# A change to a kernel

A Trainium2 kernel in Tile for eight cores. Each change is traced through the code before it is run; then its result is given, and at the end why.

## The inputs

From the reference program:

~~~python
kernel_name = 'mk_cond_seq_d2_seqx_r8_4e9589'
~~~

The reference program's inputs, by name, type and shape, before any split over the cores:

~~~text
x: bfloat16 [16, 128, 144]
cond_1152: bfloat16 [16, 144]
L0_cond_w_adaln: bfloat16 [144, 864]
L0_cond_b_adaln: bfloat16 [864]
L0_cond_w_qkv: bfloat16 [144, 432]
L0_cond_b_qkv: bfloat16 [432]
L0_cond_w_proj: bfloat16 [144, 144]
L0_cond_b_proj: bfloat16 [144]
L0_cond_w_gate: bfloat16 [144, 4]
L0_cond_w1: bfloat16 [4, 144, 576]
L0_cond_b1: bfloat16 [4, 576]
L0_cond_w2: bfloat16 [4, 576, 144]
L0_cond_b2: bfloat16 [4, 144]
L1_cond_ln1_w: bfloat16 [144]
L1_cond_ln1_b: bfloat16 [144]
L1_cond_wq: bfloat16 [144, 144]
L1_cond_wk: bfloat16 [144, 144]
L1_cond_wv: bfloat16 [144, 144]
L1_cond_wo: bfloat16 [144, 144]
L1_cond_wo_b: bfloat16 [144]
L1_cond_ln2_w: bfloat16 [144]
L1_cond_ln2_b: bfloat16 [144]
L1_cond_fc1_w: bfloat16 [144, 576]
L1_cond_fc1_b: bfloat16 [576]
L1_cond_fc2_w: bfloat16 [576, 144]
L1_cond_fc2_b: bfloat16 [144]
L1_cond_ada_w: bfloat16 [144, 864]
L1_cond_ada_b: bfloat16 [864]
~~~

## The kernel

This version passes the check below.

~~~python
import itertools
import concourse.bass as bass
from concourse import mybir
from concourse.masks import make_identity
F32 = mybir.dt.float32
HF = mybir.dt.float16
BF16 = mybir.dt.bfloat16
U32 = mybir.dt.uint32
I32 = mybir.dt.int32
AF = mybir.ActivationFunctionType
OP = mybir.AluOpType
AX = mybir.AxisListType
C = 144
HC = 72
T = 128
NH = 16
HD = 9
NB = 2
def input_shard_spec():
    return {
        "x": (("core_a", "core_b", "hbm"), None, None),
        "cond_1152": (("core_a", "core_b", "hbm"), None),
    }
def ap_of(ap, dims, extra=0):
    return bass.AP(tensor=ap.tensor, offset=ap.offset + extra, ap=[list(ap.ap[0])] + [list(d) for d in dims])
def kernel(tc, ins, outs):
    nc = tc.nc
    x = ins["x"][:]
    cond = ins["cond_1152"][:]
    out = outs[0][:]
    I = {k: v[:] for k, v in ins.items()}
    with tc.sbuf_pool(name="const", bufs=1) as cp, tc.sbuf_pool(name="work", bufs=1) as wp_, tc.psum_pool(
        name="psum", bufs=1
    ) as pp:
        ctr = [0]
        BANKS = {"0": 4, "1": 2, "x": 1, "w": 1}
        def ps(tag, dtype=F32):
            tag = str(tag)
            return pp.tile([128, 512 if dtype == F32 else 1024], dtype, name=f"ps{tag}", tag=f"ps{tag}", bufs=BANKS[tag])
        def st(shape, dtype, name):
            return wp_.tile(shape, dtype, name=name, tag=name)
        phase = {"last": None, "insts": []}
        def order(inst, prev):
            tc.add_manual_dep(inst.ins, prev.ins.name,
                              mybir.DependencyInfo(mybir.DependencyClass.NoSync, mybir.DependencyReason.DATA), reason="act table order")
        def act_phase(set_name):
            p = nc.scalar.preload_act_table_set(set_name)
            for i in phase["insts"]:
                order(p, i)
            phase["insts"] = []
            phase["last"] = p
        def act_fn(o, i, f, **kw):
            r = nc.scalar.activation(o, i, f, **kw)
            order(r, phase["last"])
            phase["insts"].append(r)
            return r
        SET_EXP = "natural_log_exp_and_others"
        act_phase(SET_EXP)
        cT = cp.tile([HC, NB, 2], BF16, name="cT")
        xin = cp.tile([128, NB, C], BF16, name="xin")
        nc.sync.dma_start(out=cT[:], in_=cond.rearrange("b (k p) -> p b k", p=HC), allow_slow_non_contiguous=True)
        nc.sync.dma_start(out=xin[:], in_=x.rearrange("b t c -> t b c"))
        warm_src = cp.tile([128, 256], BF16, name="warm_src")
        nc.vector.memset(warm_src[:], 0.0)
        def warm(n, tag="w"):
            p = ps(tag)
            for _ in range(n):
                nc.tensor.matmul(p[:, 0:256], warm_src[:, 0:128], warm_src[:], start=True, stop=True)
        def load_w(name, cols, eng, w, bias=None, wtile=None, off=0):
            t = wtile if wtile is not None else cp.tile([HC + 1, 2, cols], BF16, name=name)
            n = w.shape[-1]
            eng.dma_start(out=t[0:HC, :, off:off + n], in_=w.rearrange("(k p) n -> p k n", p=HC))
            if bias is not None:
                eng.dma_start(out=t[HC:HC + 1, 1, off:off + n], in_=bias.unsqueeze(0))
            return t
        wada = [None, None]
        wada[0] = load_w("wada0", 6 * C, nc.sync, I["L0_cond_w_adaln"], I["L0_cond_b_adaln"])
        wqkv = [None, None]
        wqkv[0] = load_w("wqkv0", 3 * C, nc.sync, I["L0_cond_w_qkv"], I["L0_cond_b_qkv"])
        sT = cp.tile([HC + 1, 2, NB], HF, name="sT")
        nc.vector.memset(sT[:], 1.0)
        th = cp.tile([HC, NB, 2], F32, name="th")
        act_fn(th[:], cT[:], AF.Exp, scale=-1.0)
        ident = cp.tile([128, 128], HF, name="ident")
        make_identity(nc, ident[:])
        w2 = cp.tile([128, 4, 6, C], BF16, name="w2")
        nc.gpsimd.memset(w2[:, :, 4:6, :].bitcast(F32), 0.0)
        ones1 = cp.tile([128, 1], F32, name="ones1")
        nc.gpsimd.memset(ones1[:], 1.0)
        mhalf = cp.tile([128, 1], F32, name="mhalf")
        nc.gpsimd.memset(mhalf[:], -0.5)
        epst = []
        for L, e in ((0, 1e-6), (1, 1e-5)):
            t = cp.tile([128, 1], F32, name=f"eps{L}")
            nc.gpsimd.memset(t[:], e)
            epst.append(t)
        wqkp = [cp.tile([128, 2, 2 * NH, 32], BF16, name=f"wqkp{L}") for L in range(2)]
        nc.gpsimd.memset(wqkp[0][:].bitcast(F32), 0.0)
        def pad_qk(L, engs):
            for k in range(2):
                r = HC + (k if L == 0 else 0)
                f = engs[k].copy if engs[k] is nc.scalar else engs[k].tensor_copy
                f(wqkp[L][0:r, k, :, 0:HD], wqkv[L][0:r, k, 0:2 * C].rearrange("p (h d) -> p h d", d=HD))
        nident = cp.tile([128, 128], HF, name="nident")
        sel = cp.tile([128, 128], BF16, name="sel")
        nc.gpsimd.memset(sel[:], 0.0)
        nc.gpsimd.memset(sel[0:1, :], 1.0)
        eix = cp.tile([128, 4], F32, name="eix")
        nc.gpsimd.iota(eix[:], [[1, 4]], base=0, channel_multiplier=0, allow_small_or_imprecise_dtypes=True)
        hT, oT, vaug, lg8 = [], [], [], []
        for b in range(NB):
            t = cp.tile([128, 2, T], HF, name=f"hT{b}")
            nc.gpsimd.memset(t[64:128, :, :], 0.0)
            nc.gpsimd.memset(t[64:HC + 1, 1, :], 1.0)
            hT.append(t)
            t = cp.tile([HC + 1, 2, T], HF, name=f"oT{b}")
            nc.gpsimd.memset(t[64:HC + 1, 1, :], 1.0)
            oT.append(t)
            t = cp.tile([128, NH, HD + 1], HF, name=f"vaug{b}")
            nc.gpsimd.memset(t[:, :, HD:HD + 1], 1.0)
            vaug.append(t)
            t = cp.tile([128, 8], F32, name=f"lg8{b}")
            nc.gpsimd.memset(t[:], -3.0e38)
            lg8.append(t)
        nc.gpsimd.memset(wqkp[1][:].bitcast(F32), 0.0)
        nc.sync.dma_start(out=w2[:, :, 0:4, :].rearrange("p e j c -> p e (j c)"),
                          in_=I["L0_cond_w2"][:, 0:512, :].rearrange("e (p j) c -> p e (j c)", j=4))
        for o in range(2):
            nc.sync.dma_start(out=w2[64 * o:64 * o + 64, o::2, 4, :], in_=I["L0_cond_w2"][o::2, 512:576, :].rearrange("e p c -> p e c"))
        nc.sync.dma_start(out=w2[0:1, :, 5, :], in_=I["L0_cond_b2"].unsqueeze(0))
        wo = [None, None]
        wo[0] = load_w("wo0", C, nc.sync, I["L0_cond_w_proj"], I["L0_cond_b_proj"])
        wg = cp.tile([HC, 2, 4], BF16, name="wg")
        nc.sync.dma_start(out=wg[:], in_=I["L0_cond_w_gate"].rearrange("(k p) n -> p k n", p=HC))
        w1 = cp.tile([HC + 1, 2, 4, 576], BF16, name="w1")
        for k in range(2):
            nc.sync.dma_start(out=w1[0:HC, k], in_=I["L0_cond_w1"][:, k * HC:(k + 1) * HC, :].rearrange("e p h -> p e h"))
        nc.sync.dma_start(out=w1[HC:HC + 1, 1], in_=I["L0_cond_b1"].unsqueeze(0))
        w1r = cp.tile([HC + 1, 2, 4, 64], BF16, name="w1r")
        wada[1] = load_w("wada1", 6 * C, nc.sync, I["L1_cond_ada_w"], I["L1_cond_ada_b"])
        lnw = cp.tile([HC, 4, 2], BF16, name="lnw")
        for i, n in enumerate(["ln1_w", "ln1_b", "ln2_w", "ln2_b"]):
            nc.sync.dma_start(out=lnw[:, i, :], in_=I["L1_cond_" + n].rearrange("(k p) -> p k", p=HC), allow_slow_non_contiguous=True)
        def w1r_copy():
            for k in range(2):
                nc.gpsimd.tensor_copy(w1r[0:HC + k, k], w1[0:HC + k, k, :, 512:576])
        wqkv[1] = cp.tile([HC + 1, 2, 3 * C], BF16, name="wqkv1")
        for i, n in enumerate(["wq", "wk", "wv"]):
            load_w("wqkv1", 0, nc.sync, I["L1_cond_" + n], None, wqkv[1], i * C)
        wo[1] = load_w("wo1", C, nc.sync, I["L1_cond_wo"], I["L1_cond_wo_b"])
        fc1 = cp.tile([HC + 1, 2, 640], BF16, name="fc1")
        nc.gpsimd.memset(fc1[:, :, 576:640], 0.0)
        load_w("fc1", 640, nc.sync, I["L1_cond_fc1_w"], I["L1_cond_fc1_b"], fc1, 0)
        fc2 = cp.tile([128, 5, C], BF16, name="fc2")
        nc.gpsimd.memset(fc2[64:128, 4, :], 0.0)
        nc.sync.dma_start(out=fc2[:, 0:4, :], in_=I["L1_cond_fc2_w"][0:512].rearrange("(j p) c -> p j c", p=128))
        nc.sync.dma_start(out=fc2[0:64, 4, :], in_=I["L1_cond_fc2_w"][512:576])
        fb2 = cp.tile([128, C], BF16, name="fb2")
        nc.gpsimd.memset(fb2[:], 0.0)
        nc.sync.dma_start(out=fb2[0:1, :], in_=I["L1_cond_fc2_b"].unsqueeze(0))
        G = [[None] * NB for _ in range(2)]
        wog = [[None] * NB for _ in range(2)]
        AB = [cp.tile([HC, 4, 2, NB], F32, name=f"ab{L}") for L in range(2)]
        def cond_mod(L, ns=(0, 1), tag="x", now=True):
            p = ps(tag)
            ab = AB[L]
            mt = p[0:HC, 0:16].rearrange("p (v c b) -> p v c b", v=4, c=2)
            for n in ns:
                for vi, v in ((2 * n, 3 * n), (2 * n + 1, 3 * n + 1)):
                    for c in range(2):
                        col = v * C + c * HC
                        nc.tensor.matmul(mt[:, vi, c, :], wada[L][0:HC, 0, col:col + HC], sT[0:HC, 0, :], start=True, stop=False)
                        nc.tensor.matmul(mt[:, vi, c, :], wada[L][:, 1, col:col + HC], sT[:, 1, :], start=False, stop=True)
            def evac(pool=True):
                n0, n1 = ns[0], ns[-1] + 1
                mt2 = p[0:HC, 0:16].rearrange("p (n s cb) -> p n s cb", n=2, s=2)[:, n0:n1]
                abv = ab.rearrange("p (n s) c b -> p n s (c b)", s=2)[:, n0:n1]
                if L == 0 and n0 == 0:
                    nc.vector.tensor_copy(abv[:, :, 0], mt2[:, :, 0])
                    nc.vector.tensor_scalar(abv[:, :, 1], mt2[:, :, 1], 1.0, None, OP.add)
                else:
                    nc.scalar.copy(abv[:, :, 0], mt2[:, :, 0])
                    nc.scalar.activation(abv[:, :, 1], mt2[:, :, 1], AF.Identity, bias=ones1[0:HC])
                if L == 1 and pool:
                    cond_pool(ns)
            if now:
                evac()
            return evac
        def cond_pool(ns):
            ab = AB[1]
            for n in ns:
                lw = lnw[:, 2 * n, :].unsqueeze(2).to_broadcast([HC, 2, NB])
                lb = lnw[:, 2 * n + 1, :].unsqueeze(2).to_broadcast([HC, 2, NB])
                tmp = cp.tile([HC, 2, NB], F32, name=f"lnt{n}")
                nc.gpsimd.tensor_tensor(tmp[:], ab[:, 2 * n + 1], lb, OP.mult)
                nc.gpsimd.tensor_tensor(ab[:, 2 * n], ab[:, 2 * n], tmp[:], OP.add)
                nc.gpsimd.tensor_tensor(ab[:, 2 * n + 1], ab[:, 2 * n + 1], lw, OP.mult)
        def cond_gate(L, b, tag="x", now=True):
            p = ps(tag)
            lh0 = sT[0:HC, 0, b:b + 1].to_broadcast([HC, 128])
            lh1 = sT[:, 1, b:b + 1].to_broadcast([HC + 1, 128])
            for gi, v in enumerate([2, 5]):
                o = p[:, gi * C:(gi + 1) * C]
                nc.tensor.matmul(o, lh0, wada[L][0:HC, 0, v * C:(v + 1) * C], start=True, stop=False)
                nc.tensor.matmul(o, lh1, wada[L][:, 1, v * C:(v + 1) * C], start=False, stop=True)
            g = cp.tile([128, 2, C], F32, name=f"G{L}{b}")
            G[L][b] = g
            def evac(f=nc.scalar.copy):
                f(g[:].rearrange("p a c -> p (a c)"), p[:, 0:2 * C])
            if now:
                evac()
            return evac
        def gate_wo(L, b):
            wg_ = cp.tile([HC + 1, 2, C], HF, name=f"wog{L}{b}")
            for k in range(2):
                r = HC + k
                nc.gpsimd.tensor_tensor(wg_[0:r, k], wo[L][0:r, k], G[L][b][0:r, 0, :], OP.mult)
            wog[L][b] = wg_
        lnmv = [None] * NB
        lnrs = [None] * NB
        lnxn = [None] * NB
        lnp = [None] * NB
        xcur = [xin[:, b, :] for b in range(NB)]
        def ln_stats(b):
            stats = st([128, 6], F32, f"bst{b}")
            nc.vector.bn_stats(stats[:], xcur[b])
            mv = st([128, 2], F32, f"mv{b}")
            nc.vector.bn_aggr(mv[:], stats[:])
            lnmv[b] = mv
        def ln_rs_act(L, b):
            lv = st([128, 1], F32, f"lv{b}")
            rs = st([128, 1], F32, f"rs{b}")
            act_fn(lv[:], lnmv[b][:, 1:2], AF.Ln, bias=epst[L][:])
            act_fn(rs[:], lv[:], AF.Exp, scale=-0.5)
            lnrs[b] = rs
        def ln_rs(L, b):
            rs = st([128, 1], F32, f"rs{b}")
            ve = st([128, 1], F32, f"ve{b}")
            nc.vector.tensor_scalar(ve[:], lnmv[b][:, 1:2], 1e-6 if L == 0 else 1e-5, None, OP.add)
            nc.gpsimd.tensor_tensor(rs[:], ve[:], mhalf[:], OP.pow)
            lnrs[b] = rs
        def run(*gens):
            gens = list(gens)
            while gens:
                for g in list(gens):
                    try:
                        next(g)
                    except StopIteration:
                        gens.remove(g)
        def ln_gen(L, b):
            stats = st([128, 6], F32, f"bst{b}")
            nc.vector.bn_stats(stats[:], xcur[b])
            yield
            mv = st([128, 2], F32, f"mv{b}")
            nc.vector.bn_aggr(mv[:], stats[:])
            lnmv[b] = mv
            yield
            ln_rs(L, b)
            yield
        def ln_xn(b):
            xn = st([128, C], HF, f"xn{b}")
            nc.vector.tensor_scalar(xn[:], xcur[b], lnmv[b][:, 0:1], lnrs[b][:], OP.subtract, OP.mult)
            lnxn[b] = xn
        def ln_T(b):
            lnp[b] = []
            for c in range(2):
                p = ps(b, HF)
                nc.tensor.transpose(p[0:HC, 0:T], lnxn[b][:, c * HC:(c + 1) * HC], ident[:])
                lnp[b].append(p)
        def ln_mod(L, n, b, second="dve"):
            A, B = AB[L][:, 2 * n + 1], AB[L][:, 2 * n]
            for c in range(2):
                o, i, sc_, bi = hT[b][0:HC, c, :], lnp[b][c][0:HC, 0:T], A[:, c, b:b + 1], B[:, c, b:b + 1]
                if c == 1 and second == "act":
                    nc.scalar.activation(o, i, AF.Identity, scale=sc_, bias=bi)
                else:
                    nc.vector.tensor_scalar(o, i, sc_, bi, OP.mult, OP.add)
        qT = [None] * NB
        kT = [None] * NB
        sc = [None] * NB
        mx = [None] * NB
        pe = [None] * NB
        def k_split(L, b, lo, hi):
            dst = st([128, 4, T], HF, f"qk1{b}")
            for n, (p, eng) in enumerate(((ps(lo), nc.vector.tensor_copy), (ps(hi), nc.scalar.copy))):
                for g in range(2):
                    for k in range(2):
                        w = wqkp[L][:, k, NH + 8 * n + 4 * g:NH + 8 * n + 4 * g + 4, :].rearrange("p h d -> p (h d)")
                        nc.tensor.matmul(p[:, g * T:(g + 1) * T], w, hT[b][:, k, :], start=(k == 0), stop=(k == 1))
                eng(dst[:, 2 * n:2 * n + 2, :].rearrange("p g t -> p (g t)"), p[:, 0:2 * T])
            kT[b] = dst
        def qk(L, b, which, eng):
            dst = st([128, 4, T], HF, f"qk{which}{b}")
            p = ps(b)
            for k in range(2):
                for g in range(4):
                    w = wqkp[L][:, k, NH * which + 4 * g:NH * which + 4 * g + 4, :].rearrange("p h d -> p (h d)")
                    nc.tensor.matmul(p[:, g * T:(g + 1) * T], w, hT[b][:, k, :], start=(k == 0 and g == 0), stop=(k == 1), skip_group_check=True)
            d = dst[:].rearrange("p g t -> p (g t)")
            if eng == "act":
                nc.scalar.copy(d, p[:])
            else:
                nc.vector.tensor_copy(d, p[:])
            (qT if which == 0 else kT)[b] = dst
        vp = [None] * NB
        def v_evac(b):
            nc.scalar.copy(vaug[b][:, :, 0:HD], vp[b][:, 0:C].rearrange("p (h d) -> p h d", d=HD))
        def vproj(L, b, evac=True, tag=None):
            r1 = HC + 1 if L == 0 else HC
            p = ps(b if tag is None else tag)
            for k in range(2):
                r = HC if k == 0 else r1
                nc.tensor.matmul(p[:, 0:C], hT[b][0:r, k, :], wqkv[L][0:r, k, 2 * C:3 * C], start=(k == 0), stop=(k == 1))
            vp[b] = p
            if evac:
                v_evac(b)
        def s_alloc(b):
            sc[b] = [None] * 4
            mx[b] = st([128, 4, 4], HF, f"mx{b}")
            pe[b] = st([128, 4, 4 * T], HF, f"P{b}")
        def s_mm(b, rs, tag=None):
            for r in rs:
                sc[b][r] = ps(0 if b == 0 else (1, 1, "x", "w")[r])
            for g in range(4):
                for r in rs:
                    nc.tensor.matmul(sc[b][r][:, g * T:(g + 1) * T], qT[b][32 * r:32 * r + 32, g, :], kT[b][32 * r:32 * r + 32, g, :],
                                     start=True, stop=True)
        def s_max(b, r):
            nc.vector.tensor_reduce(mx[b][:, r, :], sc[b][r][:].rearrange("p (g k) -> p g k", k=T), AX.X, OP.max)
        def st_mm(b, rs, mid=None):
            for g in range(4):
                for r in rs:
                    nc.tensor.matmul(sc[b][r][:, g * T:(g + 1) * T], kT[b][32 * r:32 * r + 32, g, :], qT[b][32 * r:32 * r + 32, g, :],
                                     start=(g == 0), stop=False, skip_group_check=True)
            for r in rs:
                if mid is not None and r == rs[-1]:
                    mid()
                for g in range(4):
                    nc.tensor.matmul(sc[b][r][:, g * T:(g + 1) * T], mx[b][:, r, g:g + 1].to_broadcast([128, 128]), nident[:],
                                     start=False, stop=True, skip_group_check=True)
        def s_exp(b, r):
            act_fn(pe[b][:, r, :], sc[b][r][:], AF.Exp, scale=1.0 / 3.0)
        pvp = [None] * NB
        ot = [None] * NB
        t2 = [None] * NB
        prj = [None] * NB
        def pv(b):
            p = ps(b)
            for r in range(4):
                for g in range(4):
                    h = 4 * g + r
                    nc.tensor.matmul(p[:, h * 10:(h + 1) * 10], pe[b][:, r, g * T:(g + 1) * T], vaug[b][:, h, :], start=True, stop=True)
            pvp[b] = p
        def o_norm(b):
            for _ in o_norm_gen(b):
                pass
        def o_norm_gen(b):
            v = pvp[b][:, 0:160].rearrange("p (h d) -> p h d", d=10)
            rc = st([128, NH, 1], F32, f"rc{b}")
            nc.vector.reciprocal(rc[:], v[:, :, HD:HD + 1])
            yield
            o = st([128, NH, HD], HF, f"o{b}")
            nc.vector.tensor_tensor(o[:], v[:, :, 0:HD], rc[:].to_broadcast([128, NH, HD]), OP.mult)
            ot[b] = o
            yield
        def o_T(b):
            of = ot[b][:].rearrange("p h d -> p (h d)")
            p2 = ps(b, HF)
            for c in range(2):
                nc.tensor.transpose(p2[0:HC, c * T:(c + 1) * T], of[:, c * HC:(c + 1) * HC], ident[:])
            t2[b] = p2
        def o_evac(b, f=None):
            (f or nc.scalar.copy)(oT[b][0:HC].rearrange("p c t -> p (c t)"), t2[b][0:HC, 0:2 * T])
        def proj(L, b):
            p3 = ps(b)
            for k in range(2):
                r = HC + k
                nc.tensor.matmul(p3[:, 0:C], oT[b][0:r, k, :], wog[L][b][0:r, k, :], start=(k == 0), stop=(k == 1))
            prj[b] = p3
        def x1_add(L, b):
            x1 = st([128, C], F32, f"x1_{L}{b}")
            nc.vector.tensor_tensor(x1[:], xcur[b], prj[b][:, 0:C], OP.add)
            xcur[b] = x1[:]
        rp = [None] * NB
        cw = [None] * NB
        acc = [None] * NB
        hm = [None] * NB
        def router_mm(b):
            p = ps("x")
            for k in range(2):
                nc.tensor.matmul(p[:, 0:4], hT[b][0:HC, k, :], wg[:, k, :], start=(k == 0), stop=(k == 1))
            rp[b] = p
        def router(b):
            nc.vector.tensor_copy(lg8[b][:, 0:4], rp[b][:, 0:4])
            yield
            top = st([128, 8], F32, f"top{b}")
            idx = st([128, 8], U32, f"idx{b}")
            nc.vector.max_with_indices(top[:], idx[:], lg8[b][:])
            yield
            d = st([128, 1], F32, f"d{b}")
            nc.vector.tensor_tensor(d[:], top[:, 0:1], top[:, 1:2], OP.subtract)
            yield
            th_ = st([128, 1], F32, f"thd{b}")
            act_fn(th_[:], d[:], AF.Tanh, scale=0.5)
            yield
            idf = st([128, 2], F32, f"idf{b}")
            nc.vector.tensor_copy(idf[:], idx[:, 0:2])
            yield
            g1 = st([128, 1], F32, f"g1{b}")
            g2 = st([128, 1], F32, f"g2{b}")
            nc.vector.tensor_scalar(g1[:], th_[:], 0.5, 0.5, OP.mult, OP.add)
            yield
            nc.vector.tensor_scalar(g2[:], th_[:], -0.5, 0.5, OP.mult, OP.add)
            yield
            c1 = st([128, 4], F32, f"c1{b}")
            c2 = st([128, 4], F32, f"c2{b}")
            c = st([128, 4], F32, f"cw{b}")
            nc.vector.tensor_scalar(c1[:], eix[:], idf[:, 0:1], g1[:], OP.is_equal, OP.mult)
            yield
            nc.vector.tensor_scalar(c2[:], eix[:], idf[:, 1:2], g2[:], OP.is_equal, OP.mult)
            yield
            nc.vector.tensor_tensor(c[:], c1[:], c2[:], OP.add)
            cw[b] = c
            yield
        def m1(b, e, tag=None, now=True):
            if hm[b] is None:
                hm[b] = st([128, 18, T], BF16, f"hm{b}")
            n = 4 if e < 4 else 2
            p = ps(b if tag is None else tag)
            for k in range(2):
                for i in range(n):
                    r = HC + k
                    if e < 4:
                        w = w1[0:r, k, e, 0:512].rearrange("p (m j) -> p j m", j=4)[:, i, :]
                    else:
                        w = w1r[0:r, k, 2 * i:2 * i + 2, :].rearrange("p e m -> p (e m)")
                    nc.tensor.matmul(p[:, i * T:(i + 1) * T], w, hT[b][0:r, k, :], start=(k == 0 and i == 0), stop=(k == 1), skip_group_check=True)
            def evac():
                act_fn(hm[b][:, 4 * e:4 * e + n, :].rearrange("p j t -> p (j t)"), p[:, 0:n * T], AF.Gelu_apprx_tanh)
            if now:
                evac()
            return evac
        accs = [[None] * 4 for _ in range(NB)]
        def m2(b, e, tag):
            p = ps(tag)
            accs[b][e] = p
            w = w2g[b, e][:] if (b, e) in w2g else w2[:, e]
            nc.tensor.matmul(p[:, 0:C], sel[:], w[:, 5, :], start=True, stop=False)
            nc.tensor.matmul(p[:, 0:C], hm[b][:, 16 + e // 2, :], w[:, 4, :], start=False, stop=False)
            for j in range(4):
                nc.tensor.matmul(p[:, 0:C], hm[b][:, 4 * e + j, :], w[:, j, :], start=False, stop=(j == 3))
        w2g = {}
        def fold_w2(b, e, js=(0, 6)):
            if (b, e) not in w2g:
                w2g[b, e] = cp.tile([128, 6, C], BF16, name=f"w2g{b}{e}")
            j0, j1 = js
            nc.gpsimd.tensor_tensor(w2g[b, e][:, j0:j1], w2[:, e, j0:j1], G[0][b][:, 1, :].unsqueeze(1).to_broadcast([128, j1 - j0, C]), OP.mult)
        def comb(b, e):
            src = accs[b][e][:, 0:C]
            a_ = st([128, C], F32, f"acc{b}{e}")
            sc_ = cw[b][:, e:e + 1]
            prev = acc[b][:] if acc[b] is not None else xcur[b] if (b, e) in w2g else None
            if prev is None:
                nc.vector.tensor_scalar(a_[:], src, sc_, None, OP.mult)
            else:
                nc.vector.scalar_tensor_tensor(a_[:], src, sc_, prev, OP.mult, OP.add)
            acc[b] = a_
            if e < 3 and (b, e) not in w2g and (b, e + 1) in w2g:
                t = st([128, C], F32, f"mg{b}")
                nc.vector.tensor_tensor(t[:], a_[:], G[0][b][:, 1, :], OP.mult)
                u = st([128, C], F32, f"mx1{b}")
                nc.vector.tensor_tensor(u[:], t[:], xcur[b], OP.add)
                acc[b] = u
            if e == 3:
                xcur[b] = a_[:]
        fc2g = [None] * NB
        fb2g = [None] * NB
        def fold_fc2(b):
            f = cp.tile([128, 5, C], BF16, name=f"fc2g{b}")
            nc.gpsimd.tensor_tensor(f[:], fc2[:], G[1][b][:, 1, :].unsqueeze(1).to_broadcast([128, 5, C]), OP.mult)
            fb = cp.tile([128, C], BF16, name=f"fb2g{b}")
            nc.gpsimd.tensor_tensor(fb[:], fb2[:], G[1][b][:, 1, :], OP.mult)
            fc2g[b], fb2g[b] = f, fb
        hl = [None] * NB
        f1p = {}
        def f1_act(b, i):
            j, n = ((0, 3), (3, 2))[i]
            act_fn(hl[b][:, j:j + n, :].rearrange("p j t -> p (j t)"), f1p[b, i][:, 0:n * T], AF.Gelu)
        def f1(b, i, act=True):
            if i == 0:
                hl[b] = st([128, 5, T], BF16, f"hl{b}")
            j, n = ((0, 3), (3, 2))[i]
            p = f1p[b, i] = ps(b)
            for k in range(2):
                for c in range(n):
                    r = HC + k
                    nc.tensor.matmul(p[:, c * T:(c + 1) * T], fc1[0:r, k, (j + c) * 128:(j + c + 1) * 128], hT[b][0:r, k, :],
                                     start=(k == 0 and c == 0), stop=(k == 1), skip_group_check=True)
            if act:
                f1_act(b, i)
        yout = cp.tile([128, NB, C], BF16, name="yout")
        def f2(b):
            p = ps(b)
            nc.tensor.matmul(p[:, 0:C], sel[:], fb2g[b][:], start=True, stop=False)
            for j in range(5):
                nc.tensor.matmul(p[:, 0:C], hl[b][:, j, :], fc2g[b][:, j, :], start=False, stop=(j == 4))
            nc.vector.tensor_tensor(yout[:, b, :], xcur[b], p[:, 0:C], OP.add)
        def attn_tail(L):
            a, c = 0, 1
            st_mm(a, [0])
            s_exp(a, 0)
            s_mm(c, range(4))
            for r in range(4):
                s_max(c, r)
            st_mm(a, [1])
            s_exp(a, 1)
            st_mm(a, [2, 3])
            s_exp(a, 2)
            vproj(L, c, True, 0)
            s_exp(a, 3)
            st_mm(c, [0, 1])
            s_exp(c, 0)
            s_exp(c, 1)
            if L == 0:
                pv(a)
                o_norm(a)
                st_mm(c, [2, 3], lambda: o_T(a))
                s_exp(c, 2)
                o_evac(a, nc.vector.tensor_copy)
                pad_qk(1, [nc.vector, nc.vector])
                s_exp(c, 3)
                cond_mod(L, (1,), 0)
                act_phase(SET_G[L])
                proj(L, a)
                x1_add(L, a)
                warm(4, 0)
                pv(c)
                ln_stats(a)
                ln_rs(L, a)
                fold_w2(0, 3)
                fold_w2(1, 0, (4, 6))
                ab1 = cond_mod(1, (0,), 0, False)
                o_norm(c)
                ln_xn(a)
                warm(7)
                o_T(c)
                o_evac(c)
                warm(2)
                ln_T(a)
                ln_mod(L, 1, a, "act")
                warm(1)
                ab1(False)
                proj(L, c)
                x1_add(L, c)
            else:
                st_mm(c, [2, 3])
                s_exp(c, 2)
                s_exp(c, 3)
                pv(a)
                o_norm(a)
                cond_mod(L, (1,), 0)
                act_phase(SET_G[L])
                warm(4, 0)
                o_T(a)
                o_evac(a, nc.vector.tensor_copy)
                pv(c)
                oc = o_norm_gen(c)
                next(oc)
                proj(L, a)
                x1_add(L, a)
                next(oc)
                la, lc = ln_gen(L, a), ln_gen(L, c)
                for _ in la:
                    pass
                warm(4)
                o_T(c)
                o_evac(c)
                warm(3)
                proj(L, c)
                x1_add(L, c)
                next(lc)
                ln_xn(a)
                next(lc)
                next(lc)
                warm(5)
                ln_T(a)
                ln_mod(L, 1, a, "act")
                warm(3)
        SET_G = {0: "gelu_apprx_tanh_and_others", 1: "gelu_and_others"}
        with tc.manual_schedule(engines={mybir.EngineType.PE, mybir.EngineType.Activation, mybir.EngineType.DVE, mybir.EngineType.Pool}):
            warm(14)
            nc.vector.tensor_scalar(th[:], th[:], 1.0, None, OP.add)
            nc.vector.reciprocal(th[:], th[:])
            nc.vector.tensor_tensor(sT[0:HC].rearrange("p k b -> p b k"), th[:], cT[:], OP.mult)
            ln_stats(0)
            ln_stats(1)
            ln_rs_act(0, 0)
            ln_rs_act(0, 1)
            ln_xn(0)
            cond_mod(0, (0,))
            ln_xn(1)
            pad_qk(0, [nc.scalar, nc.scalar])
            warm(2)
            ln_T(0)
            ln_mod(0, 0, 0, "act")
            p_gate = cond_gate(0, 0, "x", False)
            ln_T(1)
            ln_mod(0, 0, 1, "act")
            nc.vector.tensor_scalar(nident[:], ident[:], -1.0, None, OP.mult)
            p_gate(nc.vector.tensor_copy)
            fold_w2(0, 0)
            gate_wo(0, 0)
            warm(1)
            qk(0, 0, 0, "act")
            k_split(0, 0, 0, 0)
            vproj(0, 0)
            cond_gate(0, 1, "w")
            s_alloc(0)
            s_alloc(1)
            s_mm(0, range(4))
            qk(0, 1, 0, "act")
            qk(0, 1, 1, "act")
            for r in range(4):
                s_max(0, r)
            gate_wo(0, 1)
            fold_w2(0, 1)
            fold_w2(0, 2)
            w1r_copy()
            fold_w2(1, 0, (0, 4))
            attn_tail(0)
            router_mm(0)
            rt = router(0)
            next(rt)
            lc = ln_gen(0, 1)
            m1(0, 0)
            m1(0, 4)
            run(lc, itertools.islice(rt, 3))
            cond_pool((0,))
            fold_w2(1, 1)
            fold_w2(1, 2)
            m1(0, 1)
            for _ in range(3):
                next(rt)
            ln_xn(1)
            for _ in rt:
                pass
            m1(0, 2)
            m1(0, 3)
            ln_T(1)
            ln_mod(0, 1, 1)
            m2(0, 0, 0)
            comb(0, 0)
            m2(0, 1, 0)
            comb(0, 1)
            m2(0, 2, 0)
            router_mm(1)
            rt = router(1)
            comb(0, 2)
            next(rt)
            m2(0, 3, 0)
            comb(0, 3)
            m1(1, 0)
            m1(1, 4, 0)
            for _ in ln_gen(1, 0):
                pass
            m1(1, 1)
            for _ in range(8):
                next(rt)
            fold_w2(1, 3)
            m1(1, 2, 0)
            m1(1, 3)
            ln_xn(0)
            for _ in rt:
                pass
            m2(1, 0, "x")
            comb(1, 0)
            ln_T(0)
            ln_mod(1, 0, 0, "act")
            act_phase(SET_EXP)
            m2(1, 1, "w")
            comb(1, 1)
            m2(1, 2, 1)
            m2(1, 3, 1)
            qk(1, 0, 0, "act")
            comb(1, 2)
            comb(1, 3)
            for _ in ln_gen(1, 1):
                pass
            k_split(1, 0, 0, 0)
            vproj(1, 0)
            gs = [cond_gate(1, b, "xw"[b], False) for b in range(NB)]
            s_alloc(0)
            s_alloc(1)
            s_mm(0, range(4))
            ln_xn(1)
            s_max(0, 0)
            ln_T(1)
            ln_mod(1, 0, 1, "act")
            for b in range(NB):
                gs[b]()
                gate_wo(1, b)
            fold_fc2(0)
            fold_fc2(1)
            s_max(0, 1)
            qk(1, 1, 0, "act")
            s_max(0, 2)
            k_split(1, 1, 1, "x")
            s_max(0, 3)
            attn_tail(1)
            every = [cp.tile([64, 8, 2 * C], BF16, name=f"every{b}") for b in range(NB)]
            with tc.collective(replica_groups=[list(range(8))], shared_outs=[e[:] for e in every], sems=2) as cc:
                f1(0, 0)
                f1(0, 1)
                ln_xn(1)
                ln_T(1)
                ln_mod(1, 1, 1, "act")
                warm(1)
                f2(0)
                f1(1, 0)
                f1(1, 1)
                inc = cc.remote_dma_broadcast_einops(every[0][:], yout[:, 0, :], remote_sem=cc.sems[0], repeat="R (q t) f -> S q R (t f)", sizes={"t": 2})
                f2(1)
                cc.remote_dma_broadcast_einops(every[1][:], yout[:, 1, :], remote_sem=cc.sems[1], repeat="R (q t) f -> S q R (t f)", sizes={"t": 2})
                for b in range(NB):
                    cc.wait_inc(cc.sems[b], inc, acquire=[every[b][:]])
                    nc.sync.dma_start(out=out.rearrange("(r b) (q t) c -> b q r (t c)", b=NB, t=2)[b], in_=every[b][:])
~~~

## The check

Each version is built for the chip and then run in the instruction-level simulator with its race detector on. The run must end, and the outputs must be finite and agree with the reference within bounds. A version can fail by a data race, a semaphore race, a deadlock, NaN or inf, wrong values, a read of memory that it has not written, or a refusal by the build. The simulator fills memory that was never written with NaN and refuses most reads of bytes that still belong to an earlier tile. Tile gives a tile its slot at its first write; tiles of one tag take their slots in the order in which the code first writes them, while other ready work may be reordered; a deadlock over slots is found when the kernel is built. The race detector takes semaphore waits and drains, with what follows from them, as order. Queue order serves between TensorE's matmuls and transposes, except in the row-tile case below; on another engine it does not order a compute instruction's write after an earlier compute instruction's read, whatever the distance. It also counts as data races, when nothing orders them, two engines on one PSUM bank and 32-partition quadrant, reads included; two matmuls from different row tiles of one tiling mode into one bank and quadrant; and two Pool instructions in which different Q7 cores both read or both write the same 16 partitions, the cores being counted from each operand's start partition. A wait on an engine's compute instruction covers its earlier compute instructions. Most reads of SBUF or PSUM bytes last written under another tensor's name are refused, padding included.

## Change 1, to the kernel above

~~~diff
--- before.py
+++ after.py
@@ -236,8 +236,7 @@
         def ln_rs(L, b):
             rs = st([128, 1], F32, f"rs{b}")
             ve = st([128, 1], F32, f"ve{b}")
-            nc.vector.tensor_scalar(ve[:], lnmv[b][:, 1:2], 1e-6 if L == 0 else 1e-5, None, OP.add)
-            nc.gpsimd.tensor_tensor(rs[:], ve[:], mhalf[:], OP.pow)
+            nc.gpsimd.tensor_scalar(rs[:], lnmv[b][:, 1:2], epst[L][:], mhalf[:], OP.add, OP.pow)
             lnrs[b] = rs
         def run(*gens):
             gens = list(gens)
@@ -553,10 +552,9 @@
                 proj(L, c)
                 x1_add(L, c)
             else:
-                st_mm(c, [2, 3])
+                st_mm(c, [2, 3], lambda: pv(a))
                 s_exp(c, 2)
                 s_exp(c, 3)
-                pv(a)
                 o_norm(a)
                 cond_mod(L, (1,), 0)
                 act_phase(SET_G[L])
@@ -570,11 +568,12 @@
                 x1_add(L, a)
                 next(oc)
                 la, lc = ln_gen(L, a), ln_gen(L, c)
-                for _ in la:
-                    pass
+                next(la)
+                next(la)
                 warm(4)
                 o_T(c)
-                o_evac(c)
+                o_evac(c, nc.vector.tensor_copy)
+                next(la)
                 warm(3)
                 proj(L, c)
                 x1_add(L, c)
@@ -714,10 +713,9 @@
                 ln_xn(1)
                 ln_T(1)
                 ln_mod(1, 1, 1, "act")
-                warm(1)
-                f2(0)
                 f1(1, 0)
                 f1(1, 1)
+                f2(0)
                 inc = cc.remote_dma_broadcast_einops(every[0][:], yout[:, 0, :], remote_sem=cc.sems[0], repeat="R (q t) f -> S q R (t f)", sizes={"t": 2})
                 f2(1)
                 cc.remote_dma_broadcast_einops(every[1][:], yout[:, 1, :], remote_sem=cc.sems[1], repeat="R (q t) f -> S q R (t f)", sizes={"t": 2})
~~~

### Trace

1. The diff, hunk by hunk.
 - `ln_rs`: a DVE add into `ve` followed by a Pool `pow` becomes one Pool `tensor_scalar` on `lnmv[b][:, 1:2]` with `epst[L]` and `mhalf`, writing `rs`. `ve` is still declared.
 - `attn_tail`, L=1, first hunk: `pv(a)` moves into the `mid` callback of `st_mm(c, [2, 3], ...)`. It touches PSUM tag 0, `pe[0]` and `vaug[0]`.
 - `attn_tail`, L=1, second hunk: `la` is stepped twice, and its third step comes after `o_evac(c)`, which moves from ACT to DVE.
 - Tail: `warm(1)` is dropped, and `f2(0)` goes after `f1(1, 0)` and `f1(1, 1)`. It touches tags w, 0 and 1.

2. Are the operands of the new Pool instruction legal? `rs` is [128,1] F32 in SBUF, and the input is column 1 of `mv`, a [128,2] F32 SBUF tile. Both scalars are [128,1] F32 SBUF tiles, so they share a dtype. No PSUM operand appears, which is the thing GpSimd cannot touch. Every operand starts at partition 0, so each Q7 core stays on its own 16 partitions for input, scalars and output. `pow` already runs on Pool in the old `tensor_tensor`; the Trainium skill does not list the ALU operations of a Pool `tensor_scalar`, so a small doubt stays there.

3. Is the value the same? The order is op0 = add with scalar1 and op1 = pow with scalar2: (var + eps)^(-0.5). `for L, e in ((0, 1e-6), (1, 1e-5))` fills `epst`, so `epst[0]` is 1e-6 and `epst[1]` is 1e-5, matching the removed `1e-6 if L == 0 else 1e-5`. `mhalf` is memset to -0.5. Swapped constants are ruled out.

4. Who writes the inputs first? `nc.gpsimd.memset(t[:], e)` and `nc.gpsimd.memset(mhalf[:], -0.5)` come in the setup, before the schedule block. `mv` comes from `bn_aggr` on DVE before each call: `ln_stats(a)` in L=0, and the second step of `ln_gen` elsewhere. The Pool read of `mv` is a cross-engine read of a tracked tile, so Tile puts a semaphore on it. The next `mv` under tag `mv0` has one slot, so its `bn_aggr` on DVE waits for the Pool read and for `ln_xn`. Both were issued earlier, and what the Pool instruction waits for is earlier too, such as its `bn_aggr` and, for the one slot of `rs`, the `ln_xn` that read the previous `rs`; no cycle forms.

5. Does the orphan `ve` matter? `st(...)` names a tile that nothing writes or reads. A tile takes its slot at its first write, so this one never takes one and blocks nobody under tags `ve0` and `ve1`. No read of unwritten bytes follows, as no read exists.

6. `pv(a)` inside `st_mm`: run with rs = [2, 3]. The g loop writes kT·qT into `sc[1][2]` (tag x) and `sc[1][3]` (tag w), four columns blocks each, start only at g=0. Then r=2: the condition `r == rs[-1]` is false, and four `nident` matmuls go to x. For r=3, `mid()` runs `pv(0)`, then four `nident` matmuls go to w. Could `pv`, with `start=True` on every matmul, clear the bits of the open group in w? `first_mm` clears the 2 KiB bank of its own output only. `pv` writes `ps(0)`, a tag-0 bank, so the w group keeps its bits.

7. Which tag-0 bank does `pv` get, and when? `s_mm(0, range(4))` takes the four slots as `sc[0][0..3]`. `vproj(L, c, True, 0)` takes the slot freed by `s_exp(a, 0)`; `pv(0)` takes the one freed by `s_exp(a, 1)`. Afterwards come `cond_mod`, on the slot of `sc[0][2]`, and `warm(4, 0)`. That first-write sequence (vproj, pv, cond_mod, warm) is the same as before the move. No new slot order arises.

8. Can the earlier place deadlock PE? `pv(0)` reads `pe[0][:, 0..3]`, the last written by `s_exp(a, 3)`. On ACT that comes before `s_exp(c, 0)`. What ACT needs ahead of `s_exp(a, 3)` is `v_evac(1)`, whose matmuls PE issued before `st_mm(c, [0, 1])`. `s_exp(c, 2)` and `s_exp(c, 3)` are later on ACT, and `pv(0)` does not depend on them. PE therefore pauses and resumes. `vaug[0]` was written by `vproj(1, 0)`; the new `vaug[1]` is another tile. `o_norm(a)` still follows in program order, after `pvp[0]` is assigned.

9. `la` by hand: trip 1 does `bn_stats`, trip 2 does `bn_aggr` and sets `lnmv[0]`, and trip 3, after `o_evac(c)`, runs `ln_rs` and sets `lnrs[0]`. Is `lnrs[0]` stale when `ln_xn(a)` reads it? The order is `next(la)`, `warm(3)`, `proj`, `x1_add`, `next(lc)`, `ln_xn(a)`, so the new tile is set first. Leaving the generator at its last `yield` skips no code, since nothing follows that yield.

10. DVE `o_evac(c)`: it reads `t2[1][0:72, 0:256]`, fp16 in PSUM, and writes `oT[1][0:72]`, fp16 in SBUF; a single PSUM input is allowed. On DVE it stands after the second `next(oc)`, which makes `ot[1]`. PE's `o_T(c)` needs `ot[1]`, with `proj(a)` and `warm(4)` before it; `proj(a)` needs the earlier DVE `o_evac(a)`. So DVE waits on PE work whose DVE inputs all precede the copy. Row 72 of `oT[1]`, the ones, is outside the 0:72 write. `proj(c)` waits for the copy by its tile dependency, and its tag-1 slot is the one of `pvp[1]`, whose readers, both `oc` steps, are earlier.

11. Tail. Tag 1 sees `ln_T(1)` twice, `f1(1, 0)`, `f1(1, 1)`, `f2(1)`, with two slots. `f1(1, 0)` reuses the first transpose's bank after the DVE half of `ln_mod`, `f1(1, 1)` the second after the ACT half, `f2(1)` the first again after `f1_act(1, 0)`. None of these releases stands behind `f2(0)`, which uses tag 0. `f2(0)` reads `hl[0]`, written by `f1_act(0, 0)` and `f1_act(0, 1)`, and adds `xcur[0]`.

12. `yout[:, 0, :]` is written by `f2(0)` immediately before the first broadcast names it, and `f2(1)` stays after that broadcast. Semaphores, `inc` and `wait_inc` are untouched. The removed `warm(1)` wrote a w bank that nobody reads, so no waiting instruction loses its producer.

13. Weighing. No order, slot or value fault was found. The riskiest new access is the Pool read of `lnmv[b][:, 1:2]` straight after DVE's `nc.vector.bn_aggr(mv[:], stats[:])`; that write of the same tile closes it, through Tile's semaphore. The remaining risk is a builder refusal of `pow` in a Pool `tensor_scalar`, or of the never-written `ve`; no printed line supports either. The forecast is a pass.

Verdict before the run: it passes the check (chance of passing: 88 in 100).

### Result

The version was refused by the build.

~~~text
AssertionError: tensor_scalar on nc.gpsimd: op0=add and op1=pow must each be one of bypass, add, subtract, mult, max, min, is_equal, is_gt, is_ge, is_le, is_lt, the Pool engine's TENSOR_SCALAR op set (neuron-cc: NCC_IXCG966 "Instruction engine check failed (Pool)"; a bit-vector op pair is a Vector-engine-only form there, NCC_IBIR766). not_equal and the bit-vector ops run on nc.vector.tensor_scalar; divide, pow, mod and abs_max on neither engine's tensor_scalar
~~~

## Trying a fix

The message refuses op1=pow: a `tensor_scalar` on nc.gpsimd takes only bypass, add, subtract, mult, max, min and the listed comparisons, and pow is on neither engine's `tensor_scalar`. The only Pool `tensor_scalar` in the kernel is the line the change put into `ln_rs`, with `OP.add, OP.pow`; op0=add is allowed. Steps 2 and 13 named this as a remaining risk without settling it. The unchanged kernel built with pow in `nc.gpsimd.tensor_tensor`, so a repair can return pow to that form and keep the sum in a tile of its own. The add can stay on Pool, as the change intended, as a `tensor_tensor` with `epst[L]`: it gives var + eps in `ve`, already declared, and the next instruction raises it to `mhalf`, -0.5. Moving it to DVE would undo more.

~~~diff
--- before.py
+++ after.py
@@ -237,5 +237,6 @@
             rs = st([128, 1], F32, f"rs{b}")
             ve = st([128, 1], F32, f"ve{b}")
-            nc.gpsimd.tensor_scalar(rs[:], lnmv[b][:, 1:2], epst[L][:], mhalf[:], OP.add, OP.pow)
+            nc.gpsimd.tensor_tensor(ve[:], lnmv[b][:, 1:2], epst[L][:], OP.add)
+            nc.gpsimd.tensor_tensor(rs[:], ve[:], mhalf[:], OP.pow)
             lnrs[b] = rs
         def run(*gens):
~~~

Both new lines use a Pool `tensor_tensor`, with add and pow, forms that the passing kernel already builds. All operands are [128, 1] F32 in SBUF from partition 0, so each core keeps its 16 partitions, and Tile orders the write of `ve` before its read and the next write after it. The moves of `pv(a)`, `o_evac(c)` and `f2(0)` are the remaining risk, a small one. Chance of passing: 92 in 100.

The patched version passed the check.

The run confirms that the build takes the Pool `tensor_tensor` add and pow, and that this version, not run on a chip, meets the check's bounds. The patch cures the fault for the check. It gives up the single fused instruction: Pool issues two, linked through `ve`, but the DVE step stays out of `ln_rs`. The run proves none of the other hunks alone.

## Why change 1 failed

An ALU operation is legal per engine and per instruction, not per engine alone. Which operations a Pool `tensor_scalar` takes is known here from the message, and the build applies the list to both operation fields. Before the change `ln_rs` had no Pool `tensor_scalar`: the Vector one carried only the add, and the power ran as a Pool `tensor_tensor` against the constant tile `mhalf`.

On a chip. The build refuses this version, so no program exists and nothing reaches a chip.

The trace in hindsight. Step 2 went wrong. It asked the right question, whether the new Pool instruction is legal, but leaned on "`pow` already runs on Pool in the old `tensor_tensor`", which says nothing of another instruction's operations. It noted the doubt, and step 13 then set it aside because no printed line supported a refusal; no printed line ruled one out either.

The code gave a hint, not a proof. The kernel before the change uses `OP.pow` only in an `nc.gpsimd.tensor_tensor` against the constant tile `mhalf`, an odd way to apply a scalar exponent if a scalar form were available, and none of its `tensor_scalar` calls uses `OP.pow`.

Step 13 also listed a never-written `ve` as a possible refusal. The message does not concern it, and the patched version writes `ve` again, so no run settles that point. The refused build did not test the moves in steps 6 to 12; the patched version keeps them and passes.

To carry over. When a change moves an operation to another instruction or another engine, check the operation against what that instruction takes on that engine. Here the message refuses `pow` in `tensor_scalar` on `nc.gpsimd`, although `tensor_tensor` there takes it in the passing kernel.
